# A change to a kernel

A Trainium2 kernel in raw Bass for eight cores. Each change is traced through the code before it is run; then its result is given, and at the end why.

## The inputs

From the reference program:

~~~python
kernel_name = 'mk_prb_d1_jaxref_4096_74c1ff'
def setup_inputs(seed: int = 0):
    np.random.seed(seed)
    _w = jnp.asarray
    def _L0_attn_setup():
        import jax, jax.numpy as jnp
        import numpy as np
        HIDDEN = 4096
        NUM_HEADS = 32
        HEAD_DIM = HIDDEN // NUM_HEADS
        B, S = (2, 1024)
        def _alibi_slopes(n):
            start = 2.0 ** (-2.0 ** (-(np.log2(n) - 3)))
            return np.array([start ** (i + 1) for i in range(n)], dtype=np.float32)
        key = jax.random.key(seed)
        k1, k2, k3, k4 = jax.random.split(key, 4)
        hidden_states = jax.random.normal(k1, (B, S, HIDDEN), jnp.float32)
        Wq = jax.random.normal(k2, (HIDDEN, HIDDEN), jnp.float32) * 0.02
        Wkv = jax.random.normal(k3, (HIDDEN, 2 * HEAD_DIM), jnp.float32) * 0.02
        Wo = jax.random.normal(k4, (HIDDEN, HIDDEN), jnp.float32) * 0.02
        return {'hidden_states': hidden_states, 'Wq': Wq, 'Wkv': Wkv, 'Wo': Wo}
    _L0_attn_in = _L0_attn_setup()
    def _L0_ffn_setup():
        import jax, jax.numpy as jnp
        import numpy as np
        IN_F = 4096
        OUT_F = 4096
        RANK = 8
        NUM_EXPERTS = 64
        TOP_K = 16
        ROUTER_DIM = 16
        ALPHA = 32
        SCALING = ALPHA / TOP_K
        BOTTLENECK = NUM_EXPERTS * RANK
        key = jax.random.key(seed)
        ks = jax.random.split(key, 5)
        x = jax.random.normal(ks[0], (4, 4096, IN_F), dtype=jnp.float32)
        bound_a = float(np.sqrt(6.0 / IN_F))
        A_w = jax.random.uniform(ks[1], (BOTTLENECK, IN_F), jnp.float32, -bound_a, bound_a)
        B_w = jax.random.normal(ks[2], (OUT_F, BOTTLENECK), dtype=jnp.float32) * 0.02
        Wq_w = jax.random.normal(ks[3], (ROUTER_DIM, IN_F), dtype=jnp.float32) * 0.02
        keys = jax.random.normal(ks[4], (NUM_EXPERTS, ROUTER_DIM), dtype=jnp.float32) * 0.01
        return {'x': x, 'A_w': A_w, 'B_w': B_w, 'Wq_w': Wq_w, 'keys': keys}
    _L0_ffn_in = _L0_ffn_setup()
    _d = {
        "L0_attn_hidden_states": _L0_attn_in["hidden_states"],
        "L0_attn_Wq": _L0_attn_in["Wq"],
        "L0_attn_Wkv": _L0_attn_in["Wkv"],
        "L0_attn_Wo": _L0_attn_in["Wo"],
        "L0_ffn_A_w": _L0_ffn_in["A_w"],
        "L0_ffn_B_w": _L0_ffn_in["B_w"],
        "L0_ffn_Wq_w": _L0_ffn_in["Wq_w"],
        "L0_ffn_keys": _L0_ffn_in["keys"],
    }
    _x0 = _d["L0_attn_hidden_states"]
    _d["L0_attn_hidden_states"] = jax.random.normal(jax.random.fold_in(jax.random.key(seed), 1), (8, 2048, 4096), dtype=_x0.dtype)
    del _x0
    return _d
~~~

## The kernel

This version passes the check below.

~~~python
import numpy as np
import concourse.bass as bass
import concourse.mybir as mybir
from concourse.bass_utils import run_bass_kernel_spmd
from contextlib import ExitStack
F32 = mybir.dt.float32
BF16 = mybir.dt.bfloat16
AF = mybir.ActivationFunctionType
ALU = mybir.AluOpType
AX = mybir.AxisListType
S = 2048
D = 4096
H = 32
HD = 128
NC = 2
NT = 8
NE = 64
RK = 8
RD = 16
NK = D // 128
KO = NK + 4
SCALE = HD ** -0.5
SLOPES = [2.0 ** (-(i + 1) / 4.0) for i in range(H)]
NEG = -1.0e30
UN = H * NT
RING = [4, 2]
LT = 2
LX = 4
LAG = [3, 3]
AL = 2
ORDER = [list(range(8)), [4, 5, 6, 0, 1, 2, 3, 7]]
EARLY = 3
LNO = [1, 2, 3, 4, 5, 6, 7, 0]
KSEQ = list(range(28)) + list(range(H, H + 4)) + list(range(28, H))
OB = [6, 0, 1]
WOG = 9
WOS = 16
def unit_parts(c, qt):
    n = c * 1024 + (qt + 1) * 128
    return [(a, min(a + 1024, n)) for a in range(0, n, 1024)]
def build_program():
    nc = bass.Bass("TRN2", target_bir_lowering=False)
    dx = nc.dram_tensor("x", [S, D], F32, kind="ExternalInput").ap()
    dwq = nc.dram_tensor("wq", [H, 128, NK * 128], F32, kind="ExternalInput").ap()
    dwkv = nc.dram_tensor("wkv", [128, NK, 256], F32, kind="ExternalInput").ap()
    dawt = nc.dram_tensor("awt", [128, NK, 512], F32, kind="ExternalInput").ap()
    dwo = nc.dram_tensor("wo", [8, 128, KO, 512], F32, kind="ExternalInput").ap()
    dwqw = nc.dram_tensor("wqw", [RD, D], F32, kind="ExternalInput").ap()
    dkeyst = nc.dram_tensor("keyst", [RD, NE], F32, kind="ExternalInput").ap()
    dbase = nc.dram_tensor("base", [128, S + 128], F32, kind="ExternalInput").ap()
    dident = nc.dram_tensor("ident", [128, 128], F32, kind="ExternalInput").ap()
    dout = nc.dram_tensor("out", [S, D], F32, kind="ExternalOutput").ap()
    dxn = nc.dram_tensor("xn", [NT, 128, D], BF16, kind="Internal").ap()
    dwr = nc.dram_tensor("wr", [128, NK, NE], BF16, kind="Internal").ap()
    ctx = ExitStack()
    def sb(name, shape, dt):
        return ctx.enter_context(nc.sbuf_tensor(name, shape, dt))
    def sem(name):
        return ctx.enter_context(nc.semaphore(name))
    def sems(name, n):
        return [sem(name + str(i)) for i in range(n)]
    xnT_f = sb("xnT", [128, NT * NK * 128], BF16)
    QC_f = sb("QC", [128, NT * H * 128], BF16)
    zgT_f = sb("zgT", [128, NT * 4 * 128], BF16)
    kT = sb("kT", [128, S], BF16)
    V1 = sb("V1", [128, 16, 136], BF16)
    PP_f = sb("PP", [128, 8192], BF16)
    S_f = sb("S", [128, 4096], F32)
    ident = sb("identsb", [128, 128], BF16)
    wq_f = sb("wqsb", [128, 8192], BF16)
    base = sb("basesb", [128, S + 128], F32)
    cst = sb("cst", [128, 2, 512], BF16)
    kb = sb("kb", [128, 2, 128], BF16)
    keysT = sb("keysT", [RD, NE], BF16)
    s_sb = sb("s_sb", [128, 4, NE], F32)
    s2_sb = sb("s2_sb", [128, NE], F32)
    exps = sb("exps", [128, NE], F32)
    gnum = sb("gnum", [128, NE], F32)
    m8a = sb("m8a", [128, 8], F32)
    m8b = sb("m8b", [128, 8], F32)
    stats = sb("stats", [128, 8, 6], F32)
    mv = sb("mv", [128, 2, 2], F32)
    lnc = sb("lnc", [128, 2, 4], F32)
    cols = sb("cols", [128, 20], F32)
    PS = ctx.enter_context(nc.psum_tensor("PS", [128, 4096], F32))
    xnT = xnT_f[:].rearrange("p (t k n) -> p t k n", t=NT, k=NK)
    QC = QC_f[:].rearrange("p (t h n) -> p t h n", t=NT, h=H)
    zgT = zgT_f[:].rearrange("p (t k n) -> p t k n", t=NT, k=4)
    wqs = wq_f[:].rearrange("p (b k n) -> p b k n", b=2, k=NK)
    wo_r = xnT_f[:].rearrange("p (s k n) -> p s k n", s=WOS, k=4)
    kvr = QC_f[:, 0:NK * 320].rearrange("p (k n) -> p k n", k=NK)
    aw = QC_f[:, NK * 320:NK * 832].rearrange("p (k n) -> p k n", k=NK)
    wrt = QC_f[:, NK * 832:NK * 896].rearrange("p (k n) -> p k n", k=NK)
    xn = [QC_f[:, 28672:32768], wq_f[:, 4096:8192]]
    xn_out = [wq_f[:, 0:4096], wq_f[:, 4096:8192]]
    xn_in = [wq_f[:, 4096:8192], PP_f[:, 0:4096], PP_f[:, 4096:8192], wq_f[:, 0:4096]]
    xb = [PP_f[:].bitcast(F32), S_f[:]]
    wqw = zgT_f[0:RD, :]
    zg = cst
    xr = S_f[:, 0:2048].rearrange("p (b n) -> p b n", b=4)
    ost = S_f[:, 2048:4096].rearrange("p (b n) -> p b n", b=4)
    c_negm1, c_Z64, c_rz64, c_eps = (cols[:, i:i + 1] for i in range(4))
    c_rz = [cols[:, 12 + i:13 + i] for i in range(4)]
    c_nm = [cols[:, 8 + i:9 + i] for i in range(4)]
    def bank(i):
        return PS[:, i * 512:(i + 1) * 512]
    def tp(turn):
        return bank(4 + turn % 2).bitcast(BF16)
    def turned(e):
        return bank(2 + e % 4).bitcast(BF16)
    def slot(i):
        return PS[:, i * 1024:(i + 1) * 1024]
    def s_ring(c, s):
        w = 4096 // RING[c]
        return S_f[:, (s % RING[c]) * w:(s % RING[c] + 1) * w]
    def p_ring(c, s):
        w = 4096 // RING[c]
        return PP_f[:, (s % RING[c]) * w:(s % RING[c] + 1) * w]
    def pt_ring(c, s):
        w = 4096 // RING[c]
        return PP_f[:, 4096 + (s % RING[c]) * w:4096 + (s % RING[c] + 1) * w].rearrange("p (j n) -> p j n", n=128)
    l_c, l_wqw, l_id, l_base = sem("l_c"), sem("l_wqw"), sem("l_id"), sem("l_base")
    l_x = sems("l_x", 2)
    l_kv, l_aw = sems("l_kv", 2), sems("l_aw", 4)
    l_wr = sem("l_wr")
    l_wq = sems("l_wq", 2)
    l_wo = sems("l_wo", WOS)
    l_r = sems("l_r", 4)
    l_xn = sems("l_xn", 4)
    st_wr, st_xn, st_o = sem("st_wr"), sems("st_xn", 2), sems("st_o", 4)
    p_wr, p_x, p_kt, p_zt, p_kv, p_z, p_q, p_s, p_t, p_av, p_wo, p_o = (sem(n) for n in (
        "p_wr", "p_x", "p_kt", "p_zt", "p_kv", "p_z", "p_q", "p_s", "p_t", "p_av", "p_wo", "p_o"))
    v_set, v_wr, v_st, v_ln, v_g, v_z, v_b, v_m, v_rz, v_o = (sem(n) for n in (
        "v_set", "v_wr", "v_st", "v_ln", "v_g", "v_z", "v_b", "v_m", "v_rz", "v_o"))
    a_wr, a_ln, a_xn, a_x, a_k, a_v, a_s, a_ge, a_q, a_e, a_t, a_av = (sem(n) for n in (
        "a_wr", "a_ln", "a_xn", "a_x", "a_k", "a_v", "a_s", "a_ge", "a_q", "a_e", "a_t", "a_av"))
    PART = {}
    n = 0
    for c in range(NC):
        for s in range(UN):
            PART[(c, s)] = n
            n += len(unit_parts(c, s % NT))
        PART[(c, UN)] = n
    TURN = {}
    n = 0
    for c in range(NC):
        for s in range(UN + LX + 4):
            if s >= LX and (s - LX) % 4 == 3 and s - LX < UN:
                TURN[(c, "ctx", (s - LX) // 4)] = n
                n += 1
            if 0 <= s - LT < UN:
                for i in range(len(unit_parts(c, (s - LT) % NT))):
                    TURN[(c, "part", s - LT, i)] = n
                    n += 1
    TILE = {}
    n = 0
    for c in range(NC):
        for i in range(EARLY if c else 1):
            TILE[(c, "x", i)] = n
            n += 4
        for i in range(NT + AL + 2):
            if 0 <= i - 1 < NT:
                TILE[(c, "k", i - 1)] = n
                n += 1
            if (EARLY if c else 1) <= i + 1 < NT:
                TILE[(c, "x", i + 1)] = n
                n += 4
            if 0 <= i - AL - 1 < NT:
                TILE[(c, "z", i - AL - 1)] = n
                n += 1
        TILE[(c, "end")] = n
    def xn_src(c, i):
        if c == 0:
            return xn[i % 2], a_xn, i + 1
        if i == 0:
            return xn_in[0], a_xn, 2 * NT
        return xn_in[i % 4], l_xn[i % 4], 16 * (i // 4 + (i % 4 > 0))
    def p_sync(E):
        for c in range(NC):
            n0 = c * NT
            def load_xn(i):
                if i >= 4:
                    E.wait_ge(p_x, 4 * (NT + i - 3))
                E.wait_ge(st_xn[(i - 1) % 2], 16 * ((i - 1) // 2 + 1))
                E.dma_start(out=xn_in[i % 4], in_=dxn[i]).then_inc(l_xn[i % 4], 16)
            if c == 0:
                for t in range(2):
                    E.dma_start(out=xb[t], in_=dx[t * 128:(t + 1) * 128, :]).then_inc(l_x[t], 16)
            for i in range(NT):
                if c == 0 and i + 2 < NT:
                    E.wait_ge(a_xn, i + 1)
                    E.dma_start(out=xb[i % 2], in_=dx[(i + 2) * 128:(i + 3) * 128, :]).then_inc(l_x[i % 2], 16)
                if c == 0 and i + 2 == NT:
                    E.wait_ge(a_wr, 1)
                    E.dma_start(out=dwr, in_=wrt).then_inc(st_wr, 16)
                    E.dma_start(out=base[:], in_=dbase).then_inc(l_base, 16)
                if c and 4 <= i < NT:
                    load_xn(i)
            E.wait_ge(p_av, (c + 1) * UN)
            def load_x(k):
                r0 = (NT + ORDER[1][LNO[k]]) * 128
                E.dma_start(out=xb[0], in_=dx[r0:r0 + 128, :]).then_inc(l_x[0], 16)
            if c + 1 < NC:
                load_x(0)
            for f in range(8):
                for t in range(NT):
                    g = c * 64 + f * 8 + t
                    if c + 1 < NC and t in (3, 7) and 1 <= 2 * f + t // 7 <= NT:
                        k = 2 * f + t // 7
                        E.wait_ge(a_xn, NT + k)
                        if k < NT:
                            E.dma_start(out=dxn[LNO[k - 1]], in_=xn_out[(k - 1) % 2]).then_inc(st_xn[(k - 1) % 2], 16)
                            load_x(k)
                        else:
                            load_xn(1)
                            load_xn(2)
                            E.wait_ge(st_xn[0], 16 * 4)
                            load_xn(3)
                    if g >= 4:
                        E.wait_ge(v_o, g - 3)
                    r0 = (n0 + t) * 128
                    E.dma_start(out=xr[:, g % 4, :], in_=dx[r0:r0 + 128, f * 512:(f + 1) * 512]).then_inc(l_r[g % 4], 16)
            if c + 1 < NC:
                E.wait_ge(st_wr, 16)
                E.wait_ge(p_o, 63)
                E.dma_start(out=wrt, in_=dwr).then_inc(l_wr, 16)
    def p_pool(E):
        E.dma_start(out=ident[:], in_=dident).then_inc(l_id, 16)
        E.dma_start(out=keysT[:], in_=dkeyst).then_inc(l_c, 16)
        E.dma_start(out=wqw, in_=dwqw).then_inc(l_wqw, 16)
        for c in range(NC):
            for i in range(2):
                if i == 0:
                    if c:
                        E.wait_ge(p_o, c * 64 - 5)
                    else:
                        E.wait_ge(l_x[0], 16)
                E.dma_start(out=kvr[:, i * 16:(i + 1) * 16, 0:256], in_=dwkv[:, i * 16:(i + 1) * 16, :]).then_inc(l_kv[i], 16)
            for i in range(4):
                if i == 0:
                    if c:
                        E.wait_ge(p_o, c * 64 - 1)
                    else:
                        E.wait_ge(l_x[1], 16)
                E.dma_start(out=aw[:, i * 8:(i + 1) * 8, :], in_=dawt[:, i * 8:(i + 1) * 8, :]).then_inc(l_aw[i], 16)
            for h in range(H):
                if h == 1 or c and h == 0:
                    E.wait_ge(p_x, 4 * NT * (c + 1))
                if c * H + h >= 2:
                    E.wait_ge(p_q, 2 * (c * H + h - 1))
                E.dma_start(out=wqs[:, h % 2], in_=dwq[h].rearrange("p (k n) -> p k n", n=128)).then_inc(l_wq[h % 2], 16)
            for j in range(8 * WOG):
                gi = c * 8 * WOG + j
                if j == 0:
                    E.wait_ge(p_q, 64 * (c + 1))
                if j >= WOS:
                    fo, qo = divmod(gi - WOS, WOG)
                    if qo < WOG - 1:
                        E.wait_ge(p_wo, fo * (WOG - 1) + qo + 1)
                    else:
                        E.wait_ge(p_o, (fo + 1) * NT)
                f, q = divmod(j, WOG)
                E.dma_start(out=wo_r[:, gi % WOS], in_=dwo[f][:, q * 4:(q + 1) * 4, :]).then_inc(l_wo[gi % WOS], 16)
    def p_tensor(E):
        E.wait_ge(l_c, 16)
        E.wait_ge(l_wqw, 16)
        E.wait_ge(l_id, 16)
        for i in range(4):
            for k8 in range(8):
                k = i * 8 + k8
                mm = E.matmul(bank(2 + i)[:, k8 * NE:(k8 + 1) * NE], wqw[:, k * 128:(k + 1) * 128], keysT[:],
                              start=True, stop=True)
            mm.then_inc(p_wr, 1)
        def values(c, u):
            if c * UN + u:
                E.wait_ge(a_av, c * UN + u)
            E.wait_ge(a_t, TURN[(c, "part", u, len(unit_parts(c, u % NT)) - 1)] + 1)
            nb = c * 8 + u % NT + 1
            for j in range(nb):
                mm = E.matmul(bank(7)[:, 0:129], pt_ring(c, u)[:, j, :], V1[:, j, 0:129],
                              start=(j == 0), stop=(j == nb - 1))
            mm.then_inc(p_av, 1)
        def transposes(c, u):
            E.wait_ge(a_e, c * UN + u + 1)
            for i, (ka, kz) in enumerate(unit_parts(c, u % NT)):
                turn = TURN[(c, "part", u, i)]
                if turn >= 2:
                    E.wait_ge(a_t, turn - 1)
                for k in range(ka, kz, 128):
                    mm = E.transpose(tp(turn)[:, k - ka:k - ka + 128], p_ring(c, u)[:, k:k + 128], ident[:])
                mm.then_inc(p_t, 1)
        def context_transposes(c, hf):
            turn = TURN[(c, "ctx", hf)]
            E.wait_ge(a_av, c * UN + 4 * hf + 4)
            E.wait_ge(a_t, turn - 1)
            for j in range(4):
                mm = E.transpose(tp(turn)[:, j * 128:(j + 1) * 128], cst[:, hf % 2, j * 128:(j + 1) * 128], ident[:])
            mm.then_inc(p_t, 1)
        def query_matmuls(c, lo, hi):
            for i in range(lo, min(hi, H * 64)):
                h, r = divmod(i, 64)
                tt, k = divmod(r, NK)
                gq = c * 64 + 2 * h + tt
                if r == 0:
                    E.wait_ge(l_wq[h % 2], 16 * (c * 16 + h // 2 + 1))
                if k == 0 and gq:
                    E.wait_ge(a_q, gq)
                mm = E.matmul(bank(6).rearrange("p (t n) -> p t n", t=4), wqs[:, h % 2, k, :],
                              xnT[:, tt * 4:(tt + 1) * 4, k, :], start=(k == 0), stop=(k == NK - 1))
                if k == NK - 1:
                    mm.then_inc(p_q, 1)
        def token_transposes(c, i):
            n = c * NT + i
            src, there, value = xn_src(c, i)
            E.wait_ge(there, value)
            for q in range(4):
                e = TILE[(c, "x", i)] + q
                if e >= 4:
                    E.wait_ge(a_x, e - 3)
                for k8 in range(8):
                    k = q * 8 + k8
                    mm = E.transpose(turned(e)[:, k8 * 128:(k8 + 1) * 128],
                                     src[:, k * 128:(k + 1) * 128], ident[:])
                mm.then_inc(p_x, 1)
        def key_transpose(c, i):
            n, e = c * NT + i, TILE[(c, "k", i)]
            E.wait_ge(a_k, n + 1)
            E.wait_ge(a_x, e - 3)
            E.transpose(turned(e)[:, 0:128], kb[:, n % 2, :], ident[:]).then_inc(p_kt, 1)
        def expert_transposes(c, i):
            n, e = c * NT + i, TILE[(c, "z", i)]
            E.wait_ge(v_z, n + 1)
            E.wait_ge(a_x, e - 3)
            for j in range(4):
                mm = E.transpose(turned(e)[:, j * 128:(j + 1) * 128], zg[:, n % 2, j * 128:(j + 1) * 128], ident[:])
            mm.then_inc(p_zt, 1)
        for c in range(NC):
            if c == 0:
                E.wait_ge(v_wr, 4)
                token_transposes(0, 0)
            else:
                E.wait_ge(v_o, 64 * c)
                E.wait_ge(v_wr, 5)
            for i in range(NT + AL):
                n = c * NT + i
                if i < NT:
                    E.wait_ge(a_x, TILE[(c, "x", i)] + 4)
                    if n >= 2:
                        E.wait_ge(a_s, n - 1)
                    for k in range(NK):
                        if i == 0 and k % 16 == 0:
                            E.wait_ge(l_kv[k // 16], 16 * (c + 1))
                        mm = E.matmul(bank(n % 2)[:, 0:320], xnT[:, ORDER[c][i], k, :], kvr[:, k, :],
                                      start=(k == 0), stop=(k == NK - 1))
                    mm.then_inc(p_kv, 1)
                if 0 <= i - 1 < NT:
                    key_transpose(c, i - 1)
                if i + 1 < NT and (c == 0 or i + 1 >= EARLY):
                    token_transposes(c, i + 1)
                if i >= AL + 1:
                    expert_transposes(c, i - AL - 1)
                if i >= AL:
                    n -= AL
                    if n >= 2:
                        E.wait_ge(v_z, n - 1)
                    for k in range(NK):
                        if i == AL and k % 8 == 0:
                            E.wait_ge(l_aw[k // 8], 16 * (c + 1))
                        mm = E.matmul(bank(6 + n % 2), xnT[:, ORDER[c][i - AL], k, :], aw[:, k, :],
                                      start=(k == 0), stop=(k == NK - 1))
                    mm.then_inc(p_z, 1)
            E.wait_ge(v_z, (c + 1) * NT - 1)
            query_matmuls(c, 0, 32)
            expert_transposes(c, NT - 1)
            query_matmuls(c, 32, 72)
            E.wait_ge(a_v, (c + 1) * NT)
            E.wait_ge(a_s, (c + 1) * NT)
            E.wait_ge(a_x, TILE[(c, "end")])
            for s in range(UN):
                h, qt = divmod(s, NT)
                if qt % 4 == 0:
                    E.wait_ge(a_q, c * 64 + 2 * h + qt // 4 + 1)
                for i, (ka, kz) in enumerate(unit_parts(c, qt)):
                    if i == 1:
                        query_matmuls(c, 72 + 8 * s, 76 + 8 * s)
                    part = PART[(c, s)] + i
                    if part >= 2:
                        E.wait_ge(v_b, part - 1)
                    for k0 in range(ka, kz, 512):
                        w = min(512, kz - k0)
                        mm = E.matmul(slot(part % 2)[:, k0 - ka:k0 - ka + w], QC[:, qt, h, :], kT[:, k0:k0 + w],
                                      start=True, stop=True)
                    mm.then_inc(p_s, 1)
                if c == 0:
                    query_matmuls(c, 72 + 8 * s, 76 + 8 * s)
                if s >= LAG[c]:
                    values(c, s - LAG[c])
                query_matmuls(c, 76 + 8 * s, 80 + 8 * s)
                if s >= LX and (s - LX) % 4 == 3:
                    context_transposes(c, (s - LX) // 4)
                if s >= LT:
                    transposes(c, s - LT)
            E.wait_ge(a_t, TURN[(c, "ctx", 55)] + 1)
            for f in range(8):
                for t in range(NT):
                    g = c * 64 + f * 8 + t
                    if g % 64 == 1:
                        E.wait_ge(v_b, PART[(c, UN)])
                    if g >= 3:
                        E.wait_ge(v_o, g - 2)
                    for i in range(KO):
                        gi = c * 8 * WOG + f * WOG + i // 4
                        if t == 0 and i % 4 == 0:
                            E.wait_ge(l_wo[gi % WOS], 16 * (gi // WOS + 1))
                        if f == 0 and t == 0 and i == 5:
                            values(c, UN - 3)
                        if f == 0 and t == 0 and i == 12:
                            transposes(c, UN - 2)
                        if f == 0 and t == 0 and i == 26:
                            values(c, UN - 2)
                        if f == 0 and t == 0 and i == 32:
                            transposes(c, UN - 1)
                        if f == 0 and t == 1 and i == 8:
                            values(c, UN - 1)
                        if f == 0 and t == 1 and i == 20:
                            context_transposes(c, 63)
                        if f == 0 and t == 0 and i == KO - 4:
                            E.wait_ge(a_t, TURN[(c, "ctx", 61)] + 1)
                        if f == 0 and t % 4 == 0 and i == KO - 1:
                            E.wait_ge(a_t, TURN[(c, "ctx", 62 + t // 4)] + 1)
                        k = KSEQ[i]
                        lhs = QC[:, t, k, :] if k < H else zgT[:, t, k - H, :]
                        mm = E.matmul(bank(OB[g % 64 % 3]), lhs, wo_r[:, gi % WOS, i % 4, :],
                                      start=(i == 0), stop=(i == KO - 1))
                        if t == NT - 1 and i % 4 == 3 and i < KO - 1:
                            mm.then_inc(p_wo, 1)
                    mm.then_inc(p_o, 1)
                    if c + 1 < NC and f == 7 and 2 <= t < 2 + EARLY:
                        token_transposes(c + 1, t - 2)
    def p_vector(E):
        E.memset(V1[:, :, 128:129], 1.0).then_inc(v_set, 1)
        E.memset(c_eps, 1e-5).then_inc(v_set, 1)
        def moments(c, i):
            n = c * NT + i
            b = i % 2 if c == 0 else 0
            E.wait_ge(l_x[b], 16 * (i // 2 + 1 if c == 0 else 4 + i + 1))
            for q in range(8):
                E.bn_stats(stats[:, q, :], xb[b][:, q * 512:(q + 1) * 512]).then_inc(v_st, 1)
            E.wait_ge(v_st, 8 * (n + 1))
            if n >= 2:
                E.wait_ge(a_xn, n - 1)
            E.bn_aggr(mv[:, n % 2, :], stats[:]).then_inc(v_ln, 1)
            E.wait_ge(v_ln, 2 * n + 1)
            E.tensor_scalar_mul(lnc[:, n % 2, 0:1], mv[:, n % 2, 0:1], -1.0).then_inc(v_ln, 1)
        def gating(c, t):
            n = c * NT + t
            s = s_sb[:, n % 4, :]
            E.wait_ge(a_s, n + 1)
            if n:
                E.wait_ge(v_z, n)
            E.max(m8a[:], s).then_inc(v_g, 1)
            E.wait_ge(v_g, 8 * n + 1)
            E.tensor_scalar_mul(c_negm1, m8a[:, 0:1], -1.0).then_inc(v_g, 1)
            E.match_replace(s2_sb[:], m8a[:], s, -1.0e30).then_inc(v_g, 1)
            E.wait_ge(v_g, 8 * n + 3)
            E.max(m8b[:], s2_sb[:]).then_inc(v_g, 1)
            E.wait_ge(v_g, 8 * n + 4)
            E.tensor_scalar(s2_sb[:], s, m8b[:, 7:8], None, ALU.is_ge).then_inc(v_g, 1)
            E.wait_ge(a_ge, n + 1)
            E.wait_ge(v_g, 8 * n + 5)
            E.scalar_tensor_tensor(gnum[:], exps[:], 1.0, s2_sb[:], ALU.mult, ALU.mult,
                                   accum_out=c_Z64).then_inc(v_g, 1)
            E.wait_ge(v_g, 8 * n + 6)
            E.reciprocal(c_rz64, c_Z64).then_inc(v_g, 1)
            E.wait_ge(v_g, 8 * n + 7)
            E.tensor_scalar(gnum[:], gnum[:], c_rz64, 2.0, ALU.mult, ALU.mult).then_inc(v_g, 1)
            E.wait_ge(p_z, n + 1)
            E.wait_ge(v_g, 8 * n + 8)
            if n >= 2:
                E.wait_ge(p_zt, n - 1)
            E.tensor_tensor(zg[:, n % 2, :].rearrange("p (e r) -> p e r", r=RK),
                            bank(6 + n % 2).rearrange("p (e r) -> p e r", r=RK),
                            gnum[:].unsqueeze(2).broadcast_to([128, NE, RK]), ALU.mult).then_inc(v_z, 1)
        def one_over_sum(c, u):
            n = c * UN + u
            E.wait_ge(p_av, n + 1)
            if n >= 4:
                E.wait_ge(a_av, n - 3)
            E.reciprocal(c_rz[u % 4], bank(7)[:, 128:129]).then_inc(v_rz, 1)
        for c in range(NC):
            if c == 0:
                moments(0, 0)
                for i in range(4):
                    E.wait_ge(p_wr, i + 1)
                    E.tensor_copy(kvr[:, i * 8:(i + 1) * 8, 256:320],
                                  bank(2 + i).rearrange("p (k n) -> p k n", n=NE)).then_inc(v_wr, 1)
            for i in range(NT + AL + 1):
                if c == 0 and i + 1 < NT:
                    moments(0, i + 1)
                if i >= AL + 1:
                    gating(c, i - AL - 1)
            if c == 0:
                E.wait_ge(l_base, 16)
            else:
                for i in range(4):
                    E.wait_ge(st_o[i], 16 * 16)
            for s in range(UN + LAG[c]):
                if s < UN:
                    h, qt = divmod(s, NT)
                    parts = unit_parts(c, qt)
                    q0 = c * 1024 + qt * 128
                    if s >= RING[c]:
                        E.wait_ge(a_e, c * UN + s - RING[c] + 1)
                    for i, (ka, kz) in enumerate(parts):
                        part = PART[(c, s)] + i
                        E.wait_ge(p_s, part + 1)
                        E.scalar_tensor_tensor(s_ring(c, s)[:, ka:kz], base[:, S - q0 + ka:S - q0 + kz], SLOPES[h],
                                               slot(part % 2)[:, 0:kz - ka], ALU.mult, ALU.add).then_inc(v_b, 1)
                    if s >= LAG[c]:
                        one_over_sum(c, s - LAG[c])
                    E.wait_ge(v_b, PART[(c, s + 1)])
                    if c * UN + s >= 4:
                        E.wait_ge(a_e, c * UN + s - 3)
                    E.tensor_reduce(c_nm[s % 4], s_ring(c, s)[:, 0:parts[-1][1]], axis=AX.X, op=ALU.max,
                                    negate=True).then_inc(v_m, 1)
                else:
                    one_over_sum(c, s - LAG[c])
            for f in range(8):
                for t in range(NT):
                    g = c * 64 + f * 8 + t
                    if c + 1 < NC and f < 4 and t in (2, 6):
                        moments(c + 1, 2 * f + t // 6)
                    if c + 1 < NC and f == 7 and t == 7:
                        E.wait_ge(l_wr, 16)
                        E.tensor_copy(kvr[:, :, 256:320], wrt).then_inc(v_wr, 1)
                    E.wait_ge(p_o, g + 1)
                    E.wait_ge(l_r[g % 4], 16 * (g // 4 + 1))
                    if g >= 4:
                        E.wait_ge(st_o[g % 4], 16 * (g // 4))
                    E.tensor_add(ost[:, g % 4, :], bank(OB[g % 64 % 3]), xr[:, g % 4, :]).then_inc(v_o, 1)
    def p_scalar(E):
        def normalise(c, i):
            n = c * NT + i
            b = i % 2
            E.wait_ge(v_ln, 2 * n + 2)
            if n:
                E.wait_ge(a_ln, 3 * n)
            ln = lnc[:, n % 2, :]
            E.activation(ln[:, 1:2], mv[:, n % 2, 1:2], AF.Ln, bias=c_eps).then_inc(a_ln, 1)
            E.wait_ge(a_ln, 3 * n + 1)
            E.activation(ln[:, 2:3], ln[:, 1:2], AF.Exp, scale=-0.5).then_inc(a_ln, 1)
            E.wait_ge(a_ln, 3 * n + 2)
            E.activation(ln[:, 3:4], ln[:, 0:1], AF.Identity, scale=ln[:, 2:3]).then_inc(a_ln, 1)
            E.wait_ge(a_ln, 3 * n + 3)
            if c and i < 2:
                E.wait_ge(p_q, 64 * c)
            if c and i >= 2:
                E.wait_ge(st_xn[b], 16 * (i // 2))
            if c == 0 and i >= 2:
                E.wait_ge(p_x, 4 * (i - 1))
            E.activation(xn_out[b] if c else xn[b], xb[0 if c else b], AF.Identity, bias=ln[:, 3:4],
                         scale=ln[:, 2:3]).then_inc(a_xn, 1)
        def tokens_out(c, i):
            n = c * NT + i
            for q in range(4):
                E.wait_ge(p_x, 4 * n + q + 1)
                E.copy(xnT[:, ORDER[c][i], q * 8:(q + 1) * 8, :],
                       turned(TILE[(c, "x", i)] + q).rearrange("p (k n) -> p k n", n=128)).then_inc(a_x, 1)
        def keys_out(c, i):
            tok = c * NT + ORDER[c][i]
            E.wait_ge(p_kt, c * NT + i + 1)
            E.copy(kT[:, tok * 128:(tok + 1) * 128], turned(TILE[(c, "k", i)])[:, 0:128]).then_inc(a_x, 1)
        def experts_out(c, i):
            E.wait_ge(p_zt, c * NT + i + 1)
            E.copy(zgT[:, ORDER[c][i]],
                   turned(TILE[(c, "z", i)])[:, 0:512].rearrange("p (k n) -> p k n", n=128)).then_inc(a_x, 1)
        def evacuate(c, t):
            n = c * NT + t
            pk = bank(n % 2)
            E.wait_ge(p_kv, n + 1)
            if n >= 2:
                E.wait_ge(p_kt, n - 1)
            E.copy(kb[:, n % 2, :], pk[:, 0:128]).then_inc(a_k, 1)
            E.copy(V1[:, c * NT + ORDER[c][t], 0:128], pk[:, 128:256]).then_inc(a_v, 1)
            if n >= 4:
                E.wait_ge(v_g, 8 * (n - 3))
            E.copy(s_sb[:, n % 4, :], pk[:, 256:320]).then_inc(a_s, 1)
        def gate_exponent(c, t):
            n = c * NT + t
            E.wait_ge(v_g, 8 * n + 2)
            E.wait_ge(a_s, n + 1)
            E.activation(exps[:], s_sb[:, n % 4, :], AF.Exp, bias=c_negm1).then_inc(a_ge, 1)
        E.wait_ge(v_set, 2)
        for c in range(NC):
            if c == 0:
                normalise(0, 0)
                E.wait_ge(v_wr, 4)
                E.copy(wrt, kvr[:, :, 256:320]).then_inc(a_wr, 1)
            for i in range(NT + AL + 1):
                if 2 <= i < NT + 2:
                    keys_out(c, i - 2)
                if 1 <= i <= NT:
                    evacuate(c, i - 1)
                if i < NT and (c == 0 or i >= EARLY):
                    tokens_out(c, i)
                if i >= AL + 2:
                    experts_out(c, i - AL - 2)
                if c == 0 and i + 1 < NT:
                    normalise(0, i + 1)
                if i >= AL + 1:
                    gate_exponent(c, i - AL - 1)
            E.wait_ge(a_xn, (c + 1) * NT)
            def query_out(g):
                h, tt = divmod(g, 2)
                E.wait_ge(p_q, c * 64 + g + 1)
                E.mul(QC[:, tt * 4:(tt + 1) * 4, h, :], bank(6).rearrange("p (t n) -> p t n", t=4),
                      SCALE).then_inc(a_q, 1)
            def out_value(u):
                n, hf = c * UN + u, c * 64 + u // 4
                E.wait_ge(v_rz, n + 1)
                if u % 4 == 0:
                    if u >= 8:
                        E.wait_ge(p_t, TURN[(c, "ctx", u // 4 - 2)] + 1)
                E.mul(cst[:, hf % 2, (u % 4) * 128:(u % 4 + 1) * 128], bank(7)[:, 0:128],
                      c_rz[u % 4]).then_inc(a_av, 1)
            query_out(0)
            experts_out(c, NT - 1)
            query_out(1)
            for s in range(UN + LX):
                qt = s % NT
                if LAG[c] <= s < UN + LAG[c]:
                    out_value(s - LAG[c])
                if s < UN and s % 4 == 2 and s // 4 + 2 < 2 * H:
                    query_out(s // 4 + 2)
                if s >= LX and (s - LX) % 4 == 3:
                    h, half = divmod((s - LX) // 4, 2)
                    turn = TURN[(c, "ctx", (s - LX) // 4)]
                    E.wait_ge(p_t, turn + 1)
                    E.copy(QC[:, half * 4:half * 4 + 4, h, :],
                           tp(turn)[:, 0:512].rearrange("p (t n) -> p t n", t=4)).then_inc(a_t, 1)
                u = s - LT
                if 0 <= u < UN:
                    for i, (ka, kz) in enumerate(unit_parts(c, u % NT)):
                        turn = TURN[(c, "part", u, i)]
                        E.wait_ge(p_t, turn + 1)
                        if i == 0 and u >= RING[c]:
                            E.wait_ge(p_av, c * UN + u - RING[c] + 1)
                        E.copy(pt_ring(c, u)[:, ka // 128:kz // 128, :],
                               tp(turn)[:, 0:kz - ka].rearrange("p (j n) -> p j n", n=128)).then_inc(a_t, 1)
                if s >= UN:
                    continue
                E.wait_ge(v_m, c * UN + s + 1)
                if s >= RING[c]:
                    v = s - RING[c]
                    E.wait_ge(p_t, TURN[(c, "part", v, len(unit_parts(c, v % NT)) - 1)] + 1)
                L = c * 1024 + (qt + 1) * 128
                E.activation(p_ring(c, s)[:, 0:L], s_ring(c, s)[:, 0:L], AF.Exp, bias=c_nm[s % 4]).then_inc(a_e, 1)
            for f in range(8):
                for t in range(NT):
                    g = c * 64 + f * 8 + t
                    r0 = (c * NT + t) * 128
                    if c + 1 < NC and f < 4 and t in (2, 6):
                        normalise(c + 1, 2 * f + t // 6)
                    E.wait_ge(v_o, g + 1)
                    E.dma_start(out=dout[r0:r0 + 128, f * 512:(f + 1) * 512], in_=ost[:, g % 4, :]).then_inc(st_o[g % 4], 16)
                    if c + 1 < NC and f == 7 and 2 <= t < 2 + EARLY:
                        tokens_out(c + 1, t - 2)
        for i in range(4):
            E.wait_ge(st_o[i], 16 * 32)
    with ctx, nc.Block() as block:
        block.sync(p_sync)
        block.gpsimd(p_pool)
        block.tensor(p_tensor)
        block.vector(p_vector)
        block.scalar(p_scalar)
    return nc
def _host_constants():
    krel = np.arange(-S, 128, dtype=np.float32)
    i = np.arange(128, dtype=np.float32)
    diff = krel[None, :] - i[:, None]
    return np.where(diff <= 0, diff, NEG).astype(np.float32)
def kernel(L0_attn_hidden_states, L0_attn_Wq, L0_attn_Wkv, L0_attn_Wo,
           L0_ffn_A_w, L0_ffn_B_w, L0_ffn_Wq_w, L0_ffn_keys):
    f32 = np.float32
    x = np.ascontiguousarray(np.asarray(L0_attn_hidden_states, dtype=f32))
    wq = np.asarray(L0_attn_Wq, dtype=f32).reshape(NK, 128, H, 128).transpose(2, 1, 0, 3).reshape(H, 128, NK * 128)
    wkv = np.asarray(L0_attn_Wkv, dtype=f32).reshape(NK, 128, 256).transpose(1, 0, 2)
    awt = np.asarray(L0_ffn_A_w, dtype=f32).T.reshape(NK, 128, 512).transpose(1, 0, 2)
    wo = np.asarray(L0_attn_Wo, dtype=f32).reshape(NK, 128, 8, 512)
    bwt = np.asarray(L0_ffn_B_w, dtype=f32).T.reshape(4, 128, 8, 512)
    wob = np.concatenate([wo, bwt], axis=0)[KSEQ].transpose(2, 1, 0, 3)
    shared = {
        "wq": np.ascontiguousarray(wq),
        "wkv": np.ascontiguousarray(wkv),
        "awt": np.ascontiguousarray(awt),
        "wo": np.ascontiguousarray(wob),
        "wqw": np.ascontiguousarray(np.asarray(L0_ffn_Wq_w, dtype=f32)),
        "keyst": np.ascontiguousarray(np.asarray(L0_ffn_keys, dtype=f32).T),
        "ident": np.eye(128, dtype=f32),
        "base": _host_constants(),
    }
    nc = build_program()
    in_maps = [dict(shared, x=np.ascontiguousarray(x[i])) for i in range(8)]
    res = run_bass_kernel_spmd(nc, in_maps, core_ids=list(range(8)))
    return np.stack([r["out"] for r in res.results], axis=0)
~~~

## The check

Each version is built for the chip and then run in the instruction-level simulator with its race detector on. The run must end, and the outputs must be finite and agree with the reference within bounds. A version can fail by a data race, a semaphore race, a deadlock, NaN or inf, wrong values, a read of memory that it has not written, or a refusal by the build. The simulator fills memory that was never written with NaN and refuses most reads of bytes that still belong to an earlier tile. The race detector takes semaphore waits and drains, with what follows from them, as order. Queue order serves between TensorE's matmuls and transposes, except in the row-tile case below; on another engine it does not order a compute instruction's write after an earlier compute instruction's read, whatever the distance. It also counts as data races, when nothing orders them, two engines on one PSUM bank and 32-partition quadrant, reads included; two matmuls from different row tiles of one tiling mode into one bank and quadrant; and two Pool instructions in which different Q7 cores both read or both write the same 16 partitions, the cores being counted from each operand's start partition. A wait on an engine's compute instruction covers its earlier compute instructions. Most reads of SBUF or PSUM bytes last written under another tensor's name are refused, padding included.

## Change 1, to the kernel above

~~~diff
--- before.py
+++ after.py
@@ -25,7 +25,7 @@
 UN = H * NT
 RING = [4, 2]
 LT = 2
-LX = 4
+LX = 5
 LAG = [3, 3]
 AL = 2
 ORDER = [list(range(8)), [4, 5, 6, 0, 1, 2, 3, 7]]
@@ -38,6 +38,12 @@
 def unit_parts(c, qt):
     n = c * 1024 + (qt + 1) * 128
     return [(a, min(a + 1024, n)) for a in range(0, n, 1024)]
+def key_words(c, qt):
+    nb = c * 8 + qt + 1
+    return nb, (nb + 1) // 2
+def word_turns(c, qt):
+    m = key_words(c, qt)[1]
+    return [(a, min(a + 4, m)) for a in range(0, m, 4)]
 def build_program():
     nc = bass.Bass("TRN2", target_bir_lowering=False)
     dx = nc.dram_tensor("x", [S, D], F32, kind="ExternalInput").ap()
@@ -67,9 +73,10 @@
     PP_f = sb("PP", [128, 8192], BF16)
     S_f = sb("S", [128, 4096], F32)
     ident = sb("identsb", [128, 128], BF16)
+    identw = sb("identw", [128, 128], F32)
     wq_f = sb("wqsb", [128, 8192], BF16)
     base = sb("basesb", [128, S + 128], F32)
-    cst = sb("cst", [128, 2, 512], BF16)
+    cst_f = sb("cst", [128, 1024], BF16)
     kb = sb("kb", [128, 2, 128], BF16)
     keysT = sb("keysT", [RD, NE], BF16)
     s_sb = sb("s_sb", [128, 4, NE], F32)
@@ -96,7 +103,9 @@
     xn_in = [wq_f[:, 4096:8192], PP_f[:, 0:4096], PP_f[:, 4096:8192], wq_f[:, 0:4096]]
     xb = [PP_f[:].bitcast(F32), S_f[:]]
     wqw = zgT_f[0:RD, :]
-    zg = cst
+    zg = cst_f[:].rearrange("p (b n) -> p b n", b=2)
+    cst = cst_f[:].rearrange("p (b n two) -> p b two n", b=4, two=2)
+    cst_w = cst_f[:].bitcast(F32).rearrange("p (b n) -> p b n", b=4)
     xr = S_f[:, 0:2048].rearrange("p (b n) -> p b n", b=4)
     ost = S_f[:, 2048:4096].rearrange("p (b n) -> p b n", b=4)
     c_negm1, c_Z64, c_rz64, c_eps = (cols[:, i:i + 1] for i in range(4))
@@ -105,7 +114,7 @@
     def bank(i):
         return PS[:, i * 512:(i + 1) * 512]
     def tp(turn):
-        return bank(4 + turn % 2).bitcast(BF16)
+        return bank(4 + turn % 2)
     def turned(e):
         return bank(2 + e % 4).bitcast(BF16)
     def slot(i):
@@ -113,13 +122,20 @@
     def s_ring(c, s):
         w = 4096 // RING[c]
         return S_f[:, (s % RING[c]) * w:(s % RING[c] + 1) * w]
+    def s_halves(c, s):
+        nb, m = key_words(c, s % NT)
+        return bass.AP(S_f[:].tensor, s % RING[c] * (4096 // RING[c]),
+                       [[4096, 128], [(nb - m) * 128, 2], [1, m * 128]])
     def p_ring(c, s):
         w = 4096 // RING[c]
         return PP_f[:, (s % RING[c]) * w:(s % RING[c] + 1) * w]
     def pt_ring(c, s):
         w = 4096 // RING[c]
-        return PP_f[:, 4096 + (s % RING[c]) * w:4096 + (s % RING[c] + 1) * w].rearrange("p (j n) -> p j n", n=128)
-    l_c, l_wqw, l_id, l_base = sem("l_c"), sem("l_wqw"), sem("l_id"), sem("l_base")
+        return PP_f[:, 4096 + (s % RING[c]) * w:4096 + (s % RING[c] + 1) * w]
+    def p_halves(c, s):
+        m = key_words(c, s % NT)[1]
+        return p_ring(c, s)[:, 0:m * 256].rearrange("p (n two) -> p two n", two=2)
+    l_c, l_wqw, l_id, l_idw, l_base = sem("l_c"), sem("l_wqw"), sem("l_id"), sem("l_idw"), sem("l_base")
     l_x = sems("l_x", 2)
     l_kv, l_aw = sems("l_kv", 2), sems("l_aw", 4)
     l_wr = sem("l_wr")
@@ -149,9 +165,10 @@
                 TURN[(c, "ctx", (s - LX) // 4)] = n
                 n += 1
             if 0 <= s - LT < UN:
-                for i in range(len(unit_parts(c, (s - LT) % NT))):
+                for i in range(len(word_turns(c, (s - LT) % NT))):
                     TURN[(c, "part", s - LT, i)] = n
                     n += 1
+                TURN[(c, "unit", s - LT)] = n
     TILE = {}
     n = 0
     for c in range(NC):
@@ -191,6 +208,7 @@
                     E.wait_ge(a_xn, i + 1)
                     E.dma_start(out=xb[i % 2], in_=dx[(i + 2) * 128:(i + 3) * 128, :]).then_inc(l_x[i % 2], 16)
                 if c == 0 and i + 2 == NT:
+                    E.dma_start(out=identw[:], in_=dident).then_inc(l_idw, 16)
                     E.wait_ge(a_wr, 1)
                     E.dma_start(out=dwr, in_=wrt).then_inc(st_wr, 16)
                     E.dma_start(out=base[:], in_=dbase).then_inc(l_base, 16)
@@ -272,29 +290,32 @@
                               start=True, stop=True)
             mm.then_inc(p_wr, 1)
         def values(c, u):
+            nb, m = key_words(c, u % NT)
+            pt = pt_ring(c, u).rearrange("p (j n) -> p j n", n=128)
             if c * UN + u:
                 E.wait_ge(a_av, c * UN + u)
-            E.wait_ge(a_t, TURN[(c, "part", u, len(unit_parts(c, u % NT)) - 1)] + 1)
-            nb = c * 8 + u % NT + 1
-            for j in range(nb):
-                mm = E.matmul(bank(7)[:, 0:129], pt_ring(c, u)[:, j, :], V1[:, j, 0:129],
-                              start=(j == 0), stop=(j == nb - 1))
+            E.wait_ge(a_t, TURN[(c, "unit", u)])
+            for b in range(nb):
+                half, j = (0, b) if b < m else (1, b - nb + m)
+                mm = E.matmul(bank(7)[:, 0:129], pt[:, half * m + j, :], V1[:, b, 0:129], start=(b == 0), stop=(b == nb - 1))
             mm.then_inc(p_av, 1)
         def transposes(c, u):
+            words = p_ring(c, u).bitcast(F32)
             E.wait_ge(a_e, c * UN + u + 1)
-            for i, (ka, kz) in enumerate(unit_parts(c, u % NT)):
+            for i, (ma, mz) in enumerate(word_turns(c, u % NT)):
                 turn = TURN[(c, "part", u, i)]
                 if turn >= 2:
                     E.wait_ge(a_t, turn - 1)
-                for k in range(ka, kz, 128):
-                    mm = E.transpose(tp(turn)[:, k - ka:k - ka + 128], p_ring(c, u)[:, k:k + 128], ident[:])
+                for m in range(ma, mz):
+                    mm = E.transpose(tp(turn)[:, (m - ma) * 128:(m - ma + 1) * 128],
+                                     words[:, m * 128:(m + 1) * 128], identw[:])
                 mm.then_inc(p_t, 1)
         def context_transposes(c, hf):
             turn = TURN[(c, "ctx", hf)]
             E.wait_ge(a_av, c * UN + 4 * hf + 4)
             E.wait_ge(a_t, turn - 1)
-            for j in range(4):
-                mm = E.transpose(tp(turn)[:, j * 128:(j + 1) * 128], cst[:, hf % 2, j * 128:(j + 1) * 128], ident[:])
+            for j in range(2):
+                mm = E.transpose(tp(turn)[:, j * 128:(j + 1) * 128], cst_w[:, (2 * hf + j) % 4, :], identw[:])
             mm.then_inc(p_t, 1)
         def query_matmuls(c, lo, hi):
             for i in range(lo, min(hi, H * 64)):
@@ -376,6 +397,7 @@
             E.wait_ge(a_v, (c + 1) * NT)
             E.wait_ge(a_s, (c + 1) * NT)
             E.wait_ge(a_x, TILE[(c, "end")])
+            E.wait_ge(l_idw, 16)
             for s in range(UN):
                 h, qt = divmod(s, NT)
                 if qt % 4 == 0:
@@ -393,11 +415,11 @@
                     mm.then_inc(p_s, 1)
                 if c == 0:
                     query_matmuls(c, 72 + 8 * s, 76 + 8 * s)
+                if s >= LX and (s - LX) % 4 == 3:
+                    context_transposes(c, (s - LX) // 4)
+                query_matmuls(c, 76 + 8 * s, 80 + 8 * s)
                 if s >= LAG[c]:
                     values(c, s - LAG[c])
-                query_matmuls(c, 76 + 8 * s, 80 + 8 * s)
-                if s >= LX and (s - LX) % 4 == 3:
-                    context_transposes(c, (s - LX) // 4)
                 if s >= LT:
                     transposes(c, s - LT)
             E.wait_ge(a_t, TURN[(c, "ctx", 55)] + 1)
@@ -414,6 +436,8 @@
                             E.wait_ge(l_wo[gi % WOS], 16 * (gi // WOS + 1))
                         if f == 0 and t == 0 and i == 5:
                             values(c, UN - 3)
+                        if f == 0 and t == 0 and i == 8:
+                            context_transposes(c, 62)
                         if f == 0 and t == 0 and i == 12:
                             transposes(c, UN - 2)
                         if f == 0 and t == 0 and i == 26:
@@ -616,45 +640,45 @@
                 E.mul(QC[:, tt * 4:(tt + 1) * 4, h, :], bank(6).rearrange("p (t n) -> p t n", t=4),
                       SCALE).then_inc(a_q, 1)
             def out_value(u):
-                n, hf = c * UN + u, c * 64 + u // 4
+                n = c * UN + u
                 E.wait_ge(v_rz, n + 1)
-                if u % 4 == 0:
-                    if u >= 8:
-                        E.wait_ge(p_t, TURN[(c, "ctx", u // 4 - 2)] + 1)
-                E.mul(cst[:, hf % 2, (u % 4) * 128:(u % 4 + 1) * 128], bank(7)[:, 0:128],
-                      c_rz[u % 4]).then_inc(a_av, 1)
+                if u % 4 == 0 and u >= 8:
+                    E.wait_ge(p_t, TURN[(c, "ctx", u // 4 - 2)] + 1)
+                E.mul(cst[:, u // 2 % 4, u % 2, :], bank(7)[:, 0:128], c_rz[u % 4]).then_inc(a_av, 1)
+            def context_out(hf):
+                h, half = divmod(hf, 2)
+                turn = TURN[(c, "ctx", hf)]
+                E.wait_ge(p_t, turn + 1)
+                E.copy(QC[:, half * 4:half * 4 + 4, h, :].rearrange("p (x two) n -> p x two n", two=2),
+                       tp(turn)[:, 0:256].bitcast(BF16).rearrange("p (x n two) -> p x two n", n=128, two=2)).then_inc(a_t, 1)
             query_out(0)
             experts_out(c, NT - 1)
             query_out(1)
-            for s in range(UN + LX):
+            for s in range(UN + LX + 4):
                 qt = s % NT
-                if LAG[c] <= s < UN + LAG[c]:
-                    out_value(s - LAG[c])
+                if s >= LX and (s - LX) % 4 == 3 and s - LX < UN:
+                    context_out((s - LX) // 4)
                 if s < UN and s % 4 == 2 and s // 4 + 2 < 2 * H:
                     query_out(s // 4 + 2)
-                if s >= LX and (s - LX) % 4 == 3:
-                    h, half = divmod((s - LX) // 4, 2)
-                    turn = TURN[(c, "ctx", (s - LX) // 4)]
-                    E.wait_ge(p_t, turn + 1)
-                    E.copy(QC[:, half * 4:half * 4 + 4, h, :],
-                           tp(turn)[:, 0:512].rearrange("p (t n) -> p t n", t=4)).then_inc(a_t, 1)
                 u = s - LT
                 if 0 <= u < UN:
-                    for i, (ka, kz) in enumerate(unit_parts(c, u % NT)):
+                    m = key_words(c, u % NT)[1]
+                    for i, (ma, mz) in enumerate(word_turns(c, u % NT)):
                         turn = TURN[(c, "part", u, i)]
                         E.wait_ge(p_t, turn + 1)
                         if i == 0 and u >= RING[c]:
                             E.wait_ge(p_av, c * UN + u - RING[c] + 1)
-                        E.copy(pt_ring(c, u)[:, ka // 128:kz // 128, :],
-                               tp(turn)[:, 0:kz - ka].rearrange("p (j n) -> p j n", n=128)).then_inc(a_t, 1)
+                        out = pt_ring(c, u)[:, 0:m * 256].rearrange("p (two n) -> p two n", two=2)
+                        E.copy(out[:, :, ma * 128:mz * 128],
+                               tp(turn)[:, 0:(mz - ma) * 128].bitcast(BF16).rearrange("p (n two) -> p two n", two=2)).then_inc(a_t, 1)
+                if LAG[c] <= s < UN + LAG[c]:
+                    out_value(s - LAG[c])
                 if s >= UN:
                     continue
                 E.wait_ge(v_m, c * UN + s + 1)
                 if s >= RING[c]:
-                    v = s - RING[c]
-                    E.wait_ge(p_t, TURN[(c, "part", v, len(unit_parts(c, v % NT)) - 1)] + 1)
-                L = c * 1024 + (qt + 1) * 128
-                E.activation(p_ring(c, s)[:, 0:L], s_ring(c, s)[:, 0:L], AF.Exp, bias=c_nm[s % 4]).then_inc(a_e, 1)
+                    E.wait_ge(p_t, TURN[(c, "unit", s - RING[c])])
+                E.activation(p_halves(c, s), s_halves(c, s), AF.Exp, bias=c_nm[s % 4]).then_inc(a_e, 1)
             for f in range(8):
                 for t in range(NT):
                     g = c * 64 + f * 8 + t
~~~

### Trace

1. Hunks in order.
 - `LX` 4→5 moves the context turns.
 - `key_words` and `word_turns` are new.
 - `identw` is new (SBUF F32, 512 B); `cst_f` replaces `cst`, with views `zg`, `cst`, `cst_w`.
 - `tp` becomes an F32 bank.
 - `s_halves`, a flat `pt_ring`, `p_halves` and semaphore `l_idw` are new.
 - TURN uses word turns and gains a "unit" entry.
 - Sync loads `identw`.
 - `transposes` and `context_transposes` work on 4-byte words, and `values` takes its blocks by `half`.
 - PE waits `l_idw`, does context before values, and emits context 62 in the tail.
 - ScalarE: `out_value` moves after the part copies, `context_out` is new, and the exponent writes interleaved pairs.

2. Space. The large tiles are xnT 65536, QC 65536, zgT 8192, kT 4096, V1 4352, PP 16384, S 16384, wq 16384 and base 8704, which make 205568. The rest are ident 256, cst 2048, kb 512, keysT 128, s_sb 1024, three of 256, m8 64, stats 192 and mv, lnc, cols 128, which make 5120. The sum is 210688, and with identw it is 211200. The Trainium skill's SBUF page gives about 208 KiB usable, 212992 bytes. About 1.8 KB remain, so it fits even with small padding.

3. Do the halves read unwritten scores? The step is `(nb - m) * 128`, with two runs of `m * 128`.
 - c=0 qt=0: nb=1, m=1, step 0, so block 0 is read twice.
 - qt=2: nb=3, m=2, blocks 0-1 and 1-2.
 - c=1 qt=7: nb=16, m=8, blocks 0-7 and 8-15.

 The last element read is always nb*128, the width that VectorE wrote. The row step 4096 is S_f's row, and the later dims stay inside it. A zero step on a read is only a repeat.

4. Does the interleaved write overrun? `m*256` is at most 1024 for c=0 (w=1024) and 2048 for c=1 (w=2048). All m*256 elements are written before `words` reads m*128 words. No NaN fill is reached.

5. Are the transposed blocks matched with V1? Word block m holds key block m in the low half and nb-M+m in the high half. The copy puts them at pt blocks m and M+m, where M is the unit's word count. `half, j = (0, b) if b < m else (1, b - nb + m)`: for nb=3, b=2 gives half 1, j=1, which is key block 1+1=2. For nb=16, b=8 gives half 1, j=0, key block 8. The duplicate block is skipped for odd nb.

6. Legality. Four word blocks are 512 fp32, exactly one bank. The PSUM page says that a transpose writes its input dtype uncast, so F32 in and F32 out is consistent, and step 1 layout avoids the 2-byte pairing cases. ScalarE reads PSUM as BF16 at step 2, allowed since reads need only element alignment, and writes to SBUF. Could packed words be NaN? The high half is a finite bf16, so none is. A masked high half of zero makes a subnormal word; a movement in the input dtype keeps it, while an arithmetic flush would lose the low half. The skill does not state subnormal handling for this transpose, so a small doubt stays.

7. TURN order against the engines. Context hf is at s=4hf+8: hf=0 at 8, hf=61 at 252, hf=62 at 256, hf=63 at 260 (260-5=255 < 256). At a step TURN puts context before parts; PE emits context, query, values, transposes; ScalarE does `context_out` then part copies. In the PE tail: values 253, context 62 at i=8, transposes 254, values 254, transposes 255, values 255, context 63. TURN gives ctx 62, part 254, part 255, ctx 63. They agree. `range(UN + LX + 4)` ends at 264, so hf=63 is copied.

8. Could the new order deadlock? At PE step s, `values(s-3)` needs `out_value(s-4)` and the copy of unit s-3, both in ScalarE step s-1. Those need the transposes of PE step s-1 and v_rz(s-4), whose p_av comes from values in PE step s-1. All are earlier. Exponent s for c=1 waits for the transposes of unit s-2 at PE step s, which need exponent s-2. `query_out` at s=4j+2 needs query count 32j+96, reached by `76 + 8*s, 80 + 8*s` in the same step, before values; no cycle. In the tail, context 62 needs a_av 252, `out_value(251)` at s=254, while values 253 needs `out_value(252)` at s=255; then `context_out(62)` at s=256 frees the rest. Context 63 sits in t=1, where v_o asks nothing yet for c=0 and 63 for c=1. It progresses.

9. Is PSUM protected? A turn waits a_t turn-1, so the copy two turns back on its bank is over. Bank 7 is read by VectorE, then ScalarE after v_rz, and rewritten after a_av. Banks 4-5 are reused by the next c's token transposes after the t=4 wait on ctx 63.

10. cst slots. `u // 2 % 4` covers eight units. At u=8, `out_value` waits for ctx 0's p_t, so slots 0-1 are free. Context hf reads slots (2hf)%4 and the next, written by units 4hf..4hf+3, after a_av 4hf+4. Copying x, two to token half*4+2x+two gives qt=u%8. `zg` shares cst under the same tensor name: its last PE read precedes `out_value(0)` through p_av, and c=1's zg writes follow p_z, after context 63.

11. Are P and PT rewritten safely? Exponent s waits for "unit" s-RING, n after its last part, so all its transposes are done. The part copy waits p_av u-RING+1. `values` waits a_t of its unit. load_x into PP waits the last p_av, behind all transposes on PE.

12. QC in the tail. Head 31 half 0 is read at i=35 after ctx 62's a_t, and half 1 at t=4 after ctx 63's. Heads 28-30 are read from i=32 after ctx 61. `identw` is written by a single DMA, and PE waits l_idw 16 before its first word transpose; no other increment shares that semaphore.

13. Forecast: nothing traced fails. The riskiest new access is the strided double read of S with the packed F32 transpose; `[[4096, 128], [(nb - m) * 128, 2], [1, m * 128]]` and the "unit" waits close it. The remaining doubt is exact passage of subnormal words. A pass is expected.

Verdict before the run: it passes the check (chance of passing: 82 in 100).

### Result

The version passed the check. It also gave the right result on a Trainium2 chip.

## Why change 1 passed

A near version failed with a data race:

~~~text
PsumBankConflict: PSUM bank conflict (core 0): PE WRITE(PS) and the earlier DVE READ(PS) both use PSUM bank 7, partitions 0-31, and nothing orders them: the earlier instruction is DVE instruction #166 and engine PE is only synchronized with DVE instructions through #164.
Prior Instruction I-24011 : DVE Reciprocal out=[dt.float32@cols_set+12:[[20, 128], [1, 1]]] in=[dt.float32@PS_set+3712:[[4096, 128], [1, 1]]]  update:S[v_rz]++1
[cut]
~~~

From that version to this one (the hunks that bear on the fault; 8 others are left out):

~~~diff
--- before.py
+++ after.py
@@ -116,7 +116,4 @@
     def tp(turn):
         return bank(4 + turn % 2)
-    def av(n):
-        return bank(7)[:, n % 2 * 129:n % 2 * 129 + 129]
-    tc = bank(7)[:, 258:386]
     def turned(e):
         return bank(2 + e % 4).bitcast(BF16)
@@ -282,13 +291,12 @@
             mm.then_inc(p_wr, 1)
         def values(c, u):
-            n = c * UN + u
             nb, m = key_words(c, u % NT)
             pt = pt_ring(c, u).rearrange("p (j n) -> p j n", n=128)
-            if n >= 2:
-                E.wait_ge(a_av, n - 1)
-            E.wait_ge(a_t, PART[(c, u + 1)])
+            if c * UN + u:
+                E.wait_ge(a_av, c * UN + u)
+            E.wait_ge(a_t, TURN[(c, "unit", u)])
             for b in range(nb):
                 half, j = (0, b) if b < m else (1, b - nb + m)
-                mm = E.matmul(av(n), pt[:, half * m + j, :], V1[:, b, 0:129], start=(b == 0), stop=(b == nb - 1))
+                mm = E.matmul(bank(7)[:, 0:129], pt[:, half * m + j, :], V1[:, b, 0:129], start=(b == 0), stop=(b == nb - 1))
             mm.then_inc(p_av, 1)
         def transposes(c, u):
@@ -303,10 +311,11 @@
                                      words[:, m * 128:(m + 1) * 128], identw[:])
                 mm.then_inc(p_t, 1)
-        def context_transposes(c, x):
-            n = c * UN // 2 + x
-            E.wait_ge(a_av, 2 * n + 2)
-            if n:
-                E.wait_ge(a_c, n)
-            E.transpose(tc, cst_w[:, n % 4, :], identw[:]).then_inc(p_c, 1)
+        def context_transposes(c, hf):
+            turn = TURN[(c, "ctx", hf)]
+            E.wait_ge(a_av, c * UN + 4 * hf + 4)
+            E.wait_ge(a_t, turn - 1)
+            for j in range(2):
+                mm = E.transpose(tp(turn)[:, j * 128:(j + 1) * 128], cst_w[:, (2 * hf + j) % 4, :], identw[:])
+            mm.then_inc(p_t, 1)
         def query_matmuls(c, lo, hi):
             for i in range(lo, min(hi, H * 64)):
@@ -500,5 +511,5 @@
             if n >= 4:
                 E.wait_ge(a_av, n - 3)
-            E.reciprocal(c_rz[u % 4], av(n)[:, 128:129]).then_inc(v_rz, 1)
+            E.reciprocal(c_rz[u % 4], bank(7)[:, 128:129]).then_inc(v_rz, 1)
         for c in range(NC):
             if c == 0:
@@ -632,18 +643,20 @@
                 n = c * UN + u
                 E.wait_ge(v_rz, n + 1)
-                if u % 2 == 0 and n >= 8:
-                    E.wait_ge(p_c, n // 2 - 3)
-                E.mul(cst[:, n // 2 % 4, u % 2, :], av(n)[:, 0:128], c_rz[u % 4]).then_inc(a_av, 1)
-            def context_out(x):
-                h, t = divmod(2 * x, NT)
-                E.wait_ge(p_c, c * 128 + x + 1)
-                E.copy(QC[:, t:t + 2, h, :], tc.bitcast(BF16).rearrange("p (n two) -> p two n", two=2)).then_inc(a_c, 1)
+                if u % 4 == 0 and u >= 8:
+                    E.wait_ge(p_t, TURN[(c, "ctx", u // 4 - 2)] + 1)
+                E.mul(cst[:, u // 2 % 4, u % 2, :], bank(7)[:, 0:128], c_rz[u % 4]).then_inc(a_av, 1)
+            def context_out(hf):
+                h, half = divmod(hf, 2)
+                turn = TURN[(c, "ctx", hf)]
+                E.wait_ge(p_t, turn + 1)
+                E.copy(QC[:, half * 4:half * 4 + 4, h, :].rearrange("p (x two) n -> p x two n", two=2),
+                       tp(turn)[:, 0:256].bitcast(BF16).rearrange("p (x n two) -> p x two n", n=128, two=2)).then_inc(a_t, 1)
             query_out(0)
             experts_out(c, NT - 1)
             query_out(1)
-            for s in range(UN + LX):
+            for s in range(UN + LX + 4):
                 qt = s % NT
-                if s > LX and (s - LX) % 2 == 1:
-                    context_out((s - LX) // 2)
+                if s >= LX and (s - LX) % 4 == 3 and s - LX < UN:
+                    context_out((s - LX) // 4)
                 if s < UN and s % 4 == 2 and s // 4 + 2 < 2 * H:
                     query_out(s // 4 + 2)
~~~

The riskiest place is bank 7. TensorE writes each unit's sum there, VectorE takes `bank(7)[:, 128:129]`, and ScalarE takes `bank(7)[:, 0:128]`.

In this version `values` waits `E.wait_ge(a_av, c * UN + u)`, so unit u starts only after `out_value` of unit u-1. That call waited `v_rz`, which places it after the reciprocal of unit u-1. Both readers are therefore done before TensorE writes.

The near version put two 129-column slots and `tc` into that one bank and waited only `a_av, n - 1`, with no such wait for n below 2. That leaves the reciprocal of unit n-1 free to run beside the matmul of unit n. The message fits: `PS_set+3712` is 3584+128, the sum column of the even slot, and `cols_set+12` is `c_rz[0]`. The message does not name the PE write, but counted through the printed VectorE code #166 is the reciprocal of unit 0 and #164 the maximum of unit 2, so the write is `values` of unit 1, which has no `a_av` wait. It is not the `tc` transpose: the first of these waits `a_av, 2`, which follows the reciprocals of units 0 and 1.

The rule comes from the message and the Trainium skill's PSUM page: two engines on one bank and 32-partition quadrant collide, disjoint columns included. The page calls it a hardware error that also returns wrong reads. The near version on a chip: not run.

The trace in hindsight. The forecast was right. Step 9 decided it: "Bank 7 is read by VectorE, then ScalarE after v_rz, and rewritten after a_av". That is the chain the near version cut, though the trace gave it one sentence and named the strided score read and the packed transpose as the riskiest access instead. The near run points to bank 7. Step 6's doubt about subnormal packed words is settled as far as the right chip result on the tested inputs reaches; the simulator pass alone would not do that. Step 2's total recounts to 211200 bytes, and the build accepted it.

To carry over. When a PSUM result buffer is split into slots of one bank so that the next matmul can start earlier, check that its wait still covers every reader of the other slot, because the PSUM page counts collisions by bank and quadrant, not by column.
